# A change to a kernel

A Trainium2 kernel in Tile for eight cores. Each change is traced through the code before it is run; then its result is given, and at the end why.

## The inputs

From the reference program:

~~~python
kernel_name = 'mk_perceiver_d1_seqx_r2_6fbb17'
~~~

The reference program's inputs, by name, type and shape, before any split over the cores:

~~~text
x: bfloat16 [4, 128, 512]
ctx_1024: bfloat16 [4, 2048, 512]
L0_xattn_w_proj: bfloat16 [512, 512]
L0_xattn_b_proj: bfloat16 [512]
L0_attn_norm_w: bfloat16 [512]
L0_attn_W_in: bfloat16 [512, 192]
L0_attn_b_in: bfloat16 [192]
L0_attn_W_x: bfloat16 [64, 64]
L0_attn_b_x: bfloat16 [64]
L0_attn_W_dt: bfloat16 [64, 64]
L0_attn_b_dt: bfloat16 [64]
L0_attn_W_out: bfloat16 [64, 512]
L0_attn_b_out: bfloat16 [512]
L0_ffn_gate_w: bfloat16 [8, 512]
L0_ffn_gate_bias: bfloat16 [8]
L0_ffn_w1: bfloat16 [8, 512, 512]
L0_ffn_w3: bfloat16 [8, 512, 512]
L0_ffn_w2: bfloat16 [8, 512, 512]
L0_ffn_sw1: bfloat16 [1024, 512]
L0_ffn_sw3: bfloat16 [1024, 512]
L0_ffn_sw2: bfloat16 [512, 1024]
~~~

## The kernel

This version passes the check below. Lines that stand in the diff are not repeated here, as marked.

~~~python
import concourse.bass as bass
from concourse import mybir
from concourse.masks import make_identity
BF, F32 = mybir.dt.bfloat16, mybir.dt.float32
AF = mybir.ActivationFunctionType
ALU = mybir.AluOpType
G8 = [list(range(8))]
CB = ("core_a", "core_b")
C8 = ("core_a", "core_b", "hbm")
def input_shard_spec():
    return {
        "x": (CB, None, None),
        "ctx_1024": (CB, None, "hbm"),
        "L0_ffn_w1": (C8, None, None),
        "L0_ffn_w3": (C8, None, None),
        "L0_ffn_w2": (C8, None, None),
        "L0_ffn_sw1": ("hbm", None),
        "L0_ffn_sw3": ("hbm", None),
        "L0_ffn_sw2": (None, "hbm"),
    }
def kernel(tc, ins, outs):
    nc = tc.nc
    x, ctx = ins["x"], ins["ctx_1024"]
    pid = nc.partition_id()
    half = pid % 2
    SC = float(32.0 ** -0.5)
# ... lines 27 to 37 stand in the diff
                                in_=ctx[0, p * 512:(p + 1) * 512, :].rearrange("(c p) d -> p c d", p=128))
        winT = T([128, 1, 512], BF, "winT")
# ... lines 40 to 236 stand in the diff
                        nc.tensor.matmul(ps[:, i, :], lhsT=wT[n][:, c, i * 128:(i + 1) * 128], rhs=x3[:, :, c, :],
                                         start=(c == 0), stop=(c == 3))
            ss = T([128, 4, 128], BF, "ss")
# ... lines 240 to 286 stand in the diff
                                         start=(c == 0), stop=(c == 3))
# ... lines 288 to 318 stand in the diff
~~~

## The check

Each version is built for the chip and then run in the instruction-level simulator with its race detector on. The run must end, and the outputs must be finite and agree with the reference within bounds. A version can fail by a data race, a semaphore race, a deadlock, NaN or inf, wrong values, a read of memory that it has not written, or a refusal by the build. The simulator fills memory that was never written with NaN and refuses most reads of bytes that still belong to an earlier tile. Tile gives a tile its slot at its first write; tiles of one tag take their slots in the order in which the code first writes them, while other ready work may be reordered; a deadlock over slots is found when the kernel is built. The race detector takes semaphore waits and drains, with what follows from them, as order. Queue order serves between TensorE's matmuls and transposes, except in the row-tile case below; on another engine it does not order a compute instruction's write after an earlier compute instruction's read, whatever the distance. It also counts as data races, when nothing orders them, two engines on one PSUM bank and 32-partition quadrant, reads included; two matmuls from different row tiles of one tiling mode into one bank and quadrant; and two Pool instructions in which different Q7 cores both read or both write the same 16 partitions, the cores being counted from each operand's start partition. A wait on an engine's compute instruction covers its earlier compute instructions. Most reads of SBUF or PSUM bytes last written under another tensor's name are refused, padding included.

## Change 1, to the kernel above

~~~diff
--- before.py
+++ after.py
@@ -27,11 +27,16 @@
     with tc.sbuf_pool(name="w", bufs=1) as wp, tc.psum_pool(name="psM", bufs=1) as psM:
         def T(shape, dt, name):
             return wp.tile(shape, dt, name=name)
+        def _rsqrt(nc, out, eps, v, m):
+            nc.gpsimd.tensor_scalar(out, eps, v, None, ALU.add)
+            nc.gpsimd.tensor_tensor(out, out, m, ALU.pow)
+        ident = T([128, 128], BF, "ident")
+        make_identity(nc, ident[:])
         xt = T([128, 512], BF, "xt")
         nc.scalar.dma_start(out=xt[:], in_=x[0, :, :])
         kT = T([128, 2, 2048], BF, "kT")
-        for p in range(4):
-            nc.sync.dma_start_transpose(out=kT[:, :, p * 512:(p + 1) * 512], in_=ctx[0, p * 512:(p + 1) * 512, :])
+        for a, b in ((0, 512), (512, 1024), (1024, 2048)):
+            nc.sync.dma_start_transpose(out=kT[:, :, a:b], in_=ctx[0, a:b, :])
         vn = T([128, 16, 256], BF, "vn")
         for p in range(4):
             nc.gpsimd.dma_start(out=vn[:, 4 * p:4 * p + 4, :],
@@ -40,197 +45,304 @@
         nc.sync.dma_start_transpose(out=winT[:], in_=ins["L0_attn_W_in"][:, 0:128])
         wpT = T([128, 4, 512], BF, "wpT")
         nc.sync.dma_start_transpose(out=wpT[:], in_=ins["L0_xattn_w_proj"][:, :])
-        names = ("sw1", "sw3", "w1", "w3", "w2", "sw2")
         wT = {}
-        for n in names:
+        for n in ("sw1", "sw3", "w1", "w3", "w2", "sw2"):
             wT[n] = T([128, 4, 512], BF, n + "T")
             src = ins["L0_ffn_" + n]
             src = src[0, :, :] if n[0] == "w" else src[:, :]
             nc.sync.dma_start_transpose(out=wT[n][:], in_=src)
-        wg = T([128, 4, 64], BF, "wg")
-        nc.gpsimd.dma_start(out=wg[:], in_=ins["L0_attn_W_in"][:, 128:192].rearrange("(c p) f -> p c f", p=128))
-        wxd = T([128, 64], BF, "wxd")
-        nc.gpsimd.dma_start(out=wxd[0:64, :], in_=ins["L0_attn_W_x"][:, :])
-        nc.gpsimd.dma_start(out=wxd[64:128, :], in_=ins["L0_attn_W_dt"][:, :])
-        wdt0 = T([64, 64], BF, "wdt0")
-        nc.gpsimd.dma_start(out=wdt0[:], in_=ins["L0_attn_W_dt"][:, :])
-        nw = T([128, 4], BF, "nw")
-        nc.gpsimd.dma_start(out=nw[:], in_=ins["L0_attn_norm_w"][:].rearrange("(c p) -> p c", p=128))
-        binc = T([64, 3], BF, "binc")
-        nc.gpsimd.dma_start(out=binc[:], in_=ins["L0_attn_b_in"][:].rearrange("(c p) -> p c", p=64))
-        bxd = T([64, 2], BF, "bxd")
-        nc.gpsimd.dma_start(out=bxd[:, 0:1], in_=ins["L0_attn_b_x"][:].rearrange("(p c) -> p c", c=1))
-        nc.gpsimd.dma_start(out=bxd[:, 1:2], in_=ins["L0_attn_b_dt"][:].rearrange("(p c) -> p c", c=1))
-        wor = T([64, 512], BF, "wor")
-        nc.gpsimd.dma_start(out=wor[:], in_=ins["L0_attn_W_out"][:, :])
-        woA = T([65, 512], BF, "woA")
-        nc.gpsimd.dma_start(out=woA[64:65, :], in_=ins["L0_attn_b_out"][:].rearrange("(o d) -> o d", o=1))
-        gwn = T([8, 512], BF, "gwn")
-        nc.gpsimd.dma_start(out=gwn[:], in_=ins["L0_ffn_gate_w"][:, :])
-        gbb = T([64, 8], BF, "gbb")
-        nc.gpsimd.dma_start(out=gbb[:], in_=ins["L0_ffn_gate_bias"][:].partition_broadcast(64))
-        bpb = T([128, 512], BF, "bpb")
-        nc.gpsimd.dma_start(out=bpb[:], in_=ins["L0_xattn_b_proj"][:].partition_broadcast(128))
-        idd = T([128, 256], BF, "idd")
-        make_identity(nc, idd[:, 0:128])
-        nc.gpsimd.tensor_copy(idd[:, 128:256], idd[:, 0:128])
-        ident = idd[:, 0:128]
-        perm = T([128, 128], BF, "perm")
-        nc.vector.tensor_copy(perm[:], idd[:, bass.ds(half * 64, 128)])
-        eps5 = T([128, 1], F32, "eps5")
-        nc.vector.memset(eps5[:], 1e-5)
-        ec = T([128, 8], F32, "ec")
-        nc.vector.memset(ec[:], 2.718281828459045)
+        epsP = T([128, 2], F32, "epsP")
+        nc.vector.memset(epsP[:, 0:1], 1e-5)
+        nc.vector.memset(epsP[:, 1:2], 1e-13)
         mh = T([128, 2], F32, "mh")
         nc.vector.memset(mh[:], -0.5)
-        va = T([128, 16, 8, 33], BF, "va")
-        nc.gpsimd.memset(va[:, :, :, 32:33], 1.0)
         qbd = T([128, 2, 4, 128], BF, "qbd")
         nc.vector.memset(qbd[:], 0.0)
-        yT = T([65, 128], BF, "yT")
-        nc.vector.memset(yT[64:65, :], 1.0)
+        va = T([128, 16, 8, 33], BF, "va")
+        nc.vector.memset(va[:, :, :, 32:33], 1.0)
         st = T([128, 6], F32, "st")
         mv = T([128, 2], F32, "mv")
         nc.vector.bn_stats(st[:], xt[:])
         nc.vector.bn_aggr(mv[:], st[:])
-        lnv = T([128, 1], F32, "lnv")
-        nc.scalar.activation(lnv[:], mv[:, 1:2], AF.Ln, bias=eps5[:])
         rs = T([128, 1], F32, "rs")
-        nc.scalar.activation(rs[:], lnv[:], AF.Exp, scale=-0.5)
+        _rsqrt(nc, rs[:], epsP[:, 0:1], mv[:, 1:2], mh[:, 0:1])
         xq = T([128, 256], BF, "xq")
         nc.vector.tensor_scalar(xq[:], xt[:, bass.ds(half * 256, 256)], mv[:, 0:1], rs[:], ALU.subtract, ALU.mult)
         for g in range(2):
-            tq = psM.tile([128, 128], BF, name="tq", tag=("m2" if g else "m"))
-            nc.tensor.transpose(tq[:], xq[:, g * 128:(g + 1) * 128], ident)
+            tq = psM.tile([128, 128], BF, name="tq", tag="b%d" % (1 + g))
+            nc.tensor.transpose(tq[:], xq[:, g * 128:(g + 1) * 128], ident[:])
             for h in range(4):
                 eng = nc.vector.tensor_copy if h % 2 else nc.scalar.copy
                 eng(qbd[32 * h:32 * h + 32, g, h, :], tq[32 * h:32 * h + 32, :])
         for p in range(4):
             nc.vector.tensor_copy(va[:, 4 * p:4 * p + 4, :, 0:32],
                                   vn[:, 4 * p:4 * p + 4, :].rearrange("p c (h d) -> p c h d", h=8))
-        with tc.psum_pool(name="psS", bufs=3) as psS:
-            O = psM.tile([128, 8, 33], F32, name="O", tag="m")
+        gq = nc.gpsimd
+        wg = T([128, 4, 64], BF, "wg")
+        gq.dma_start(out=wg[:], in_=ins["L0_attn_W_in"][:, 128:192].rearrange("(c p) f -> p c f", p=128))
+        wxd = T([128, 128], BF, "wxd")
+        nc.vector.memset(wxd[:], 0.0)
+        gq.dma_start(out=wxd[0:64, 0:64], in_=ins["L0_attn_W_x"][:, :])
+        gq.dma_start(out=wxd[64:128, 64:128], in_=ins["L0_attn_W_dt"][:, :])
+        nw = T([128, 4], BF, "nw")
+        gq.dma_start(out=nw[:], in_=ins["L0_attn_norm_w"][:].rearrange("(c p) -> p c", p=128))
+        wpn = T([128, 4, 512], BF, "wpn")
+        gq.dma_start(out=wpn[:], in_=ins["L0_xattn_w_proj"][:, :].rearrange("(c p) e -> p c e", p=128))
+        bpb = T([128, 512], BF, "bpb")
+        gq.dma_start(out=bpb[:], in_=ins["L0_xattn_b_proj"][:].partition_broadcast(128))
+        binu = T([128, 1], BF, "binu")
+        gq.dma_start(out=binu[:], in_=ins["L0_attn_b_in"][0:128].rearrange("(p c) -> p c", c=1))
+        brw = T([1, 192], BF, "brw")
+        gq.dma_start(out=brw[:, 0:64], in_=ins["L0_attn_b_x"][:].rearrange("(o d) -> o d", o=1))
+        gq.dma_start(out=brw[:, 64:128], in_=ins["L0_attn_b_dt"][:].rearrange("(o d) -> o d", o=1))
+        gq.dma_start(out=brw[:, 128:192], in_=ins["L0_attn_b_in"][128:192].rearrange("(o d) -> o d", o=1))
+        wor = T([65, 512], BF, "wor")
+        gq.dma_start(out=wor[0:64, :], in_=ins["L0_attn_W_out"][:, :])
+        gq.dma_start(out=wor[64:65, :], in_=ins["L0_attn_b_out"][:].rearrange("(o d) -> o d", o=1))
+        gwn = T([8, 512], BF, "gwn")
+        gq.dma_start(out=gwn[:], in_=ins["L0_ffn_gate_w"][:, :])
+        gbb = T([128, 8], BF, "gbb")
+        gq.dma_start(out=gbb[:], in_=ins["L0_ffn_gate_bias"][:].partition_broadcast(128))
+        def scores(sc, c, stop=True):
+            for g in range(2):
+                nc.tensor.matmul(sc[:, g * 512:(g + 1) * 512], lhsT=kT[:, g, c * 128:(c + 1) * 128],
+                                 rhs=qbd[:, g, :, :].rearrange("p h t -> p (h t)"), start=True, stop=stop)
+        def pv(O, P, c):
+            for h in range(8):
+                nc.tensor.matmul(O[:, h, :], lhsT=P[:, h * 128:(h + 1) * 128], rhs=va[:, c, h, :],
+                                 start=(c == 0 and h == 0), stop=(c == 15), skip_group_check=True)
+        On = T([128, 8, 32], BF, "On")
+        rec = T([128, 8, 1], F32, "rec")
+        def normalise(O):
+            nc.vector.reciprocal(rec[:], O[:, :, 32:33])
+            nc.vector.tensor_tensor(On[:], O[:, :, 0:32], rec[:].to_broadcast([128, 8, 32]), ALU.mult)
+        with tc.psum_pool(name="psS", bufs=2) as psS:
+            O = psM.tile([128, 8, 33], F32, name="O", tag="b0")
             for c in range(16):
                 sc = psS.tile([128, 1024], F32, name="sc")
-                for g in range(2):
-                    nc.tensor.matmul(sc[:, g * 512:(g + 1) * 512], lhsT=kT[:, g, c * 128:(c + 1) * 128],
-                                     rhs=qbd[:, g, :, :].rearrange("p h t -> p (h t)"), start=True, stop=True)
+                scores(sc, c)
                 P = wp.tile([128, 1024], BF, name="P", bufs=3)
                 nc.scalar.activation(P[:], sc[:], AF.Exp, scale=SC)
-                for h in range(8):
-                    nc.tensor.matmul(O[:, h, :], lhsT=P[:, h * 128:(h + 1) * 128], rhs=va[:, c, h, :],
-                                     start=(c == 0 and h == 0), stop=(c == 15), skip_group_check=True)
-            wf = T([128, 4, 3, 64], BF, "wf")
-            for c in range(4):
-                pu = psM.tile([128, 64], F32, name="pu", tag="m2")
-                nc.tensor.matmul(pu[:], lhsT=winT[0:64, 0, c * 128:(c + 1) * 128], rhs=wxd[0:64, :], start=True, stop=True)
-                nc.vector.tensor_scalar(wf[:, c, 0, :], pu[:], nw[:, c:c + 1], None, ALU.mult)
-                pd = psM.tile([128, 64], F32, name="pd", tag="m2")
-                nc.tensor.matmul(pd[:], lhsT=winT[64:128, 0, c * 128:(c + 1) * 128], rhs=wxd[64:128, :], start=True, stop=True)
-                nc.vector.tensor_scalar(wf[:, c, 1, :], pd[:], nw[:, c:c + 1], None, ALU.mult)
-                nc.vector.tensor_scalar(wf[:, c, 2, :], wg[:, c, :], nw[:, c:c + 1], None, ALU.mult)
-            bc = T([64, 3], F32, "bc")
-            pb = psM.tile([64, 2], F32, name="pb", tag="m2")
-            nc.tensor.matmul(pb[:, 0:1], lhsT=wxd[0:64, :], rhs=binc[:, 0:1], start=True, stop=True)
-            nc.tensor.matmul(pb[:, 1:2], lhsT=wdt0[:], rhs=binc[:, 1:2], start=True, stop=True)
-            nc.vector.tensor_tensor(bc[:, 0:2], pb[:], bxd[:], ALU.add)
-            nc.vector.tensor_scalar(bc[:, 1:2], bc[:, 1:2], 0.5, None, ALU.mult)
-            nc.vector.tensor_scalar(bc[:, 2:3], binc[:, 2:3], 0.5, None, ALU.mult)
-            nc.gpsimd.tensor_scalar(woA[0:64, :], wor[:], 0.25, None, ALU.mult)
+                pv(O, P, c)
+            nrm = T([128, 16, 8], F32, "nrm")
+            for p in range(4):
+                sq = wp.tile([128, 1024], BF, name="sq", bufs=2)
+                vv = vn[:, 4 * p:4 * p + 4, :].rearrange("p c d -> p (c d)")
+                nc.vector.tensor_tensor(sq[:], vv, vv, ALU.mult)
+                nc.vector.tensor_reduce(nrm[:, 4 * p:4 * p + 4, :].rearrange("p c h -> p (c h)"),
+                                        sq[:].rearrange("p (g d) -> p g d", d=32), mybir.AxisListType.X, ALU.add)
+            qs = T([128, 256], BF, "qs")
+            nc.vector.tensor_tensor(qs[:], xq[:], xq[:], ALU.mult)
+            qn = T([128, 8], F32, "qn")
+            nc.vector.tensor_reduce(qn[:], qs[:].rearrange("p (g d) -> p g d", d=32), mybir.AxisListType.X, ALU.add)
+            mxs = T([128, 2], BF, "mxs")
+            nc.vector.reduce_max(mxs[:, 0:1], nrm[:].rearrange("p c h -> p (c h)"), axis=mybir.AxisListType.X)
+            nc.vector.reduce_max(mxs[:, 1:2], qn[:], axis=mybir.AxisListType.X)
+            pg = psM.tile([1, 2, 128], F32, name="pg", tag="b3")
+            for j in range(2):
+                nc.tensor.matmul(pg[:, j, :], lhsT=mxs[:, j:j + 1], rhs=ident[:], start=True, stop=True)
+            g2 = T([1, 2], F32, "g2")
+            nc.vector.reduce_max(g2[:], pg[:], axis=mybir.AxisListType.X)
+            gp = T([1, 1], F32, "gp")
+            nc.vector.tensor_tensor(gp[:], g2[:, 0:1], g2[:, 1:2], ALU.mult)
+            flag = T([1, 1], mybir.dt.int32, "flag")
+            nc.vector.tensor_scalar(flag[:], gp[:], float(32 * 75.0 ** 2), None, ALU.is_le)
+            wf = T([128, 4, 192], BF, "wf")
+            for c in range(4):
+                pu = psM.tile([128, 2, 64], F32, name="pu", tag="b3")
+                nc.tensor.matmul(pu[:].rearrange("p a b -> p (a b)"), lhsT=winT[:, 0, c * 128:(c + 1) * 128], rhs=wxd[:], start=True, stop=True)
+                nc.vector.tensor_scalar(wf[:, c, 0:64], pu[:, 0, :], nw[:, c:c + 1], None, ALU.mult)
+                nc.vector.tensor_scalar(wf[:, c, 64:128], pu[:, 1, :], nw[:, c:c + 1], 0.5, ALU.mult, ALU.mult)
+                nc.vector.tensor_scalar(wf[:, c, 128:192], wg[:, c, :], nw[:, c:c + 1], 0.5, ALU.mult, ALU.mult)
+            on5 = T([128, 128], BF, "on5")
+            nc.vector.memset(on5[:], 1.0 / 512)
+            cm = psM.tile([128, 192], F32, name="cm", tag="b3")
+            for c in range(4):
+                nc.tensor.matmul(cm[:], lhsT=on5[:], rhs=wf[:, c, :], start=(c == 0), stop=(c == 3))
+            cms = T([128, 192], F32, "cms")
+            nc.vector.tensor_copy(cms[:], cm[:])
+            wfc = T([128, 4, 193], BF, "wfc")
+            nc.vector.memset(wfc[:, :, 192:193], 1.0 / 512)
+            nc.vector.tensor_tensor(wfc[:, :, 0:192], wf[:], cms[:].unsqueeze(1).to_broadcast([128, 4, 192]), ALU.subtract)
+            M = T([128, 4, 193], BF, "M")
+            for k in range(4):
+                pm = psM.tile([128, 193], F32, name="pm", tag="b3")
+                for c in range(4):
+                    nc.tensor.matmul(pm[:], lhsT=wpn[:, c, k * 128:(k + 1) * 128], rhs=wfc[:, c, :],
+                                     start=(c == 0), stop=(c == 3))
+                nc.vector.tensor_copy(M[:, k, :], pm[:])
+            bro = psM.tile([1, 2, 64], F32, name="bro", tag="b3")
+            nc.tensor.matmul(bro[:].rearrange("p a b -> p (a b)"), lhsT=binu[:], rhs=wxd[:], start=True, stop=True)
+            brow = T([1, 192], F32, "brow")
+            nc.vector.tensor_tensor(brow[:, 0:128], bro[:].rearrange("p a b -> p (a b)"), brw[:, 0:128], ALU.add)
+            nc.vector.tensor_copy(brow[:, 128:192], brw[:, 128:192])
+            nc.vector.tensor_scalar(brow[:, 64:192], brow[:, 64:192], 0.5, None, ALU.mult)
+            bhl = T([1, 2, 192], BF, "bhl")
+            nc.vector.tensor_copy(bhl[:, 0, :], brow[:])
+            nc.vector.tensor_tensor(bhl[:, 1, :], brow[:], bhl[:, 0, :], ALU.subtract)
+            one = T([1, 128], BF, "one")
+            nc.vector.memset(one[:], 1.0)
             xb = T([128, 512], F32, "xb")
             nc.gpsimd.tensor_tensor(xb[:], xt[:], bpb[:], ALU.add)
+            xbb = T([128, 512], BF, "xbb")
+            xbm = T([128, 1], F32, "xbm")
+            nc.vector.tensor_copy(xbb[:], xb[:])
+            nc.vector.reduce_sum(xbm[:], xb[:], axis=mybir.AxisListType.X)
+            nc.vector.tensor_scalar(xbm[:], xbm[:], 1.0 / 512, None, ALU.mult)
+            xbc = T([128, 512], BF, "xbc")
+            nc.vector.tensor_scalar(xbc[:], xb[:], xbm[:], None, ALU.subtract)
+            wm = T([128, 4], F32, "wm")
+            nc.vector.reduce_sum(wm[:], wpT[:], axis=mybir.AxisListType.X)
+            nc.vector.tensor_scalar(wm[:], wm[:], 1.0 / 512, None, ALU.mult)
+            wpc = T([128, 4, 512], BF, "wpc")
+            for k in range(4):
+                nc.vector.tensor_scalar(wpc[:, k, :], wpT[:, k, :], wm[:, k:k + 1], None, ALU.subtract)
+            xbT = T([128, 4, 128], BF, "xbT")
+            tx = psM.tile([128, 4, 128], BF, name="tx", tag="b3")
+            for c in range(4):
+                nc.tensor.transpose(tx[:, c, :], xbb[:, c * 128:(c + 1) * 128], ident[:])
+            nc.vector.tensor_copy(xbT[:], tx[:])
+            ppre = psM.tile([128, 193], F32, name="ppre", tag="b2")
+            for c in range(4):
+                nc.tensor.matmul(ppre[:], lhsT=xbT[:, c, :], rhs=wfc[:, c, :], start=(c == 0), stop=False, skip_group_check=True)
+            x1c = psM.tile([128, 512], F32, name="x1c", tag="b1")
+            nc.tensor.matmul(x1c[:], lhsT=ident[:], rhs=xbc[:], start=True, stop=False, skip_group_check=True)
+            wos = T([65, 2], F32, "wos")
+            nc.vector.memset(wos[0:64, 1:2], 0.25)
+            nc.vector.memset(wos[64:65, 1:2], 1.0)
+            nc.vector.reduce_sum(wos[:, 0:1], wor[:], axis=mybir.AxisListType.X)
+            nc.vector.tensor_scalar(wos[:, 0:1], wos[:, 0:1], 1.0 / 512, None, ALU.mult)
+            woc = T([65, 513], BF, "woc")
+            nc.vector.tensor_scalar(woc[:, 0:512], wor[:], wos[:, 0:1], wos[:, 1:2], ALU.subtract, ALU.mult)
+            nc.vector.tensor_scalar(woc[:, 512:513], wos[:, 0:1], wos[:, 1:2], None, ALU.mult)
+            yT = T([65, 128], BF, "yT")
+            nc.vector.memset(yT[64:65, :], 1.0)
             gwT = T([128, 4, 8], BF, "gwT")
-            for c in range(4):
-                pg = psM.tile([128, 8], BF, name="pg", tag="m2")
-                nc.tensor.transpose(pg[:], gwn[:, c * 128:(c + 1) * 128], idd[0:8, 0:8])
-                nc.vector.tensor_copy(gwT[:, c, :], pg[:])
-            rec = T([128, 8, 1], F32, "rec")
-            nc.vector.reciprocal(rec[:], O[:, :, 32:33])
-            On = T([128, 8, 32], BF, "On")
-            nc.vector.tensor_tensor(On[:], O[:, :, 0:32], rec[:].to_broadcast([128, 8, 32]), ALU.mult)
-            tO = psM.tile([128, 2, 128], BF, name="tO", tag="m2")
+            pw = psM.tile([128, 4, 8], BF, name="pw", tag="b3")
+            for c in range(4):
+                nc.tensor.transpose(pw[:, c, :], gwn[:, c * 128:(c + 1) * 128], ident[0:8, 0:8])
+            nc.vector.tensor_copy(gwT[:], pw[:])
+            perm = T([128, 128], BF, "perm")
+            nc.vector.tensor_copy(perm[:, 0:64], ident[:, bass.ds(half * 64, 64)])
+            nc.vector.tensor_copy(perm[:, 64:128], ident[:, bass.ds((pid + 1) % 2 * 64, 64)])
+            pz2 = T([128, 2, 128], BF, "pz2")
+            nc.vector.memset(pz2[:], 0.0)
+            nc.vector.tensor_copy(pz2[:, 0, 0:64], perm[:, 0:64])
+            nc.vector.tensor_copy(pz2[:, 1, 64:128], perm[:, 0:64])
+            ec = T([128, 8], F32, "ec")
+            nc.vector.memset(ec[:], 2.718281828459045)
+            normalise(O)
+            safe = nc.values_load(flag[:], min_val=0, max_val=1)
+            with tc.If(safe == 0, preferred_fallthrough_block=False):
+                mxp = T([128, 8, 4], F32, "mxp")
+                for g in range(2):
+                    for h in range(4):
+                        for kc in range(4):
+                            sn = psS.tile([128, 512], F32, name="sn", tag="sc")
+                            nc.tensor.matmul(sn[:], lhsT=qbd[:, g, h, :], rhs=kT[:, g, kc * 512:(kc + 1) * 512], start=True, stop=True)
+                            nc.vector.reduce_max(mxp[:, 4 * g + h, kc:kc + 1], sn[:], axis=mybir.AxisListType.X)
+                mxb = T([128, 8], BF, "mxb")
+                nc.vector.reduce_max(mxb[:], mxp[:], axis=mybir.AxisListType.X)
+                tm = psM.tile([8, 128], BF, name="tm", tag="b3")
+                nc.tensor.transpose(tm[:], mxb[:], ident[:])
+                mxr = T([8, 8, 128], BF, "mxr")
+                nc.vector.tensor_copy(mxr[:, 0, :], tm[:])
+                for h in range(1, 8):
+                    nc.vector.tensor_copy(mxr[:, h, :], mxr[:, 0, :])
+                nc.vector.tensor_tensor(mxr[:], mxr[:], ident[0:8, 0:8].unsqueeze(2).to_broadcast([8, 8, 128]), ALU.mult)
+                neg = T([8, 128], BF, "neg")
+                nc.vector.memset(neg[:], -1.0)
+                O2 = psM.tile([128, 8, 33], F32, name="O2", tag="b0")
+                for c in range(16):
+                    s2 = psS.tile([128, 1024], F32, name="s2", tag="sc")
+                    scores(s2, c, stop=False)
+                    for g in range(2):
+                        nc.tensor.matmul(s2[:, g * 512:(g + 1) * 512], lhsT=neg[:],
+                                         rhs=mxr[:, 4 * g:4 * g + 4, :].rearrange("p h t -> p (h t)"), start=False, stop=True)
+                    P2 = wp.tile([128, 1024], BF, name="P2", bufs=2)
+                    nc.scalar.activation(P2[:], s2[:], AF.Exp, scale=SC)
+                    pv(O2, P2, c)
+                normalise(O2)
+            tO = psM.tile([128, 2, 128], BF, name="tO", tag="b3")
             for j in range(2):
-                nc.tensor.transpose(tO[:, j, :], On[:, 4 * j:4 * j + 4, :].rearrange("p h d -> p (h d)"), ident)
+                nc.tensor.transpose(tO[:, j, :], On[:, 4 * j:4 * j + 4, :].rearrange("p h d -> p (h d)"), ident[:])
             oT = T([128, 256], BF, "oT")
             nc.vector.tensor_copy(oT[:], tO[:].rearrange("p a b -> p (a b)"))
+        def bcast(dst, src, **kw):
+            with tc.collective(replica_groups=G8, shared_outs=[dst], sems=1) as cc:
+                (r,) = cc.sems
+                n = cc.remote_dma_broadcast_einops(dst, src, remote_sem=r, **kw)
+                cc.wait_inc(r, n, acquire=[dst])
         evO = T([128, 8, 256], BF, "evO")
-        with tc.collective(replica_groups=G8, shared_outs=[evO[:]], sems=1) as cc:
-            (r,) = cc.sems
-            n = cc.remote_dma_broadcast_einops(evO[:], oT[:], remote_sem=r, repeat="R p f -> S p R f")
-            cc.wait_inc(r, n, acquire=[evO[:]])
-        with tc.psum_pool(name="psF", bufs=1) as psF:
-            def stats(src, tag):
-                s = T([128, 6], F32, "st" + tag)
-                m = T([128, 2], F32, "mv" + tag)
-                nc.vector.bn_stats(s[:], src)
-                nc.vector.bn_aggr(m[:], s[:])
-                return m
-            pp = psM.tile([128, 512], F32, name="pp", tag="m")
+        bcast(evO[:], oT[:], repeat="R p f -> S p R f")
+        with tc.psum_pool(name="psF", bufs=2) as psF:
+            def oTk(k):
+                return evO[:, bass.ds((pid // 2) * 2 + k // 2, 1), (k % 2) * 128:(k % 2) * 128 + 128].rearrange("p o t -> p (o t)")
             for k in range(4):
-                nc.tensor.matmul(pp[:], lhsT=evO[:, bass.ds((pid // 2) * 2 + k // 2, 1), (k % 2) * 128:(k % 2) * 128 + 128].rearrange("p o t -> p (o t)"),
-                                 rhs=wpT[:, k, :], start=(k == 0), stop=(k == 3))
-            x1 = T([128, 512], F32, "x1")
-            nc.vector.tensor_tensor(x1[:], pp[:], xb[:], ALU.add)
-            m1 = stats(x1[:], "1")
-            ve = T([128, 2], F32, "ve")
-            nc.vector.tensor_scalar(ve[:, 0:1], m1[:, 1:2], 1e-5, None, ALU.add)
-            nc.vector.tensor_scalar(ve[:, 1:2], m1[:, 1:2], 1.0 + 1e-8, 1e-13, ALU.mult, ALU.add)
+                nc.tensor.matmul(x1c[:], lhsT=oTk(k), rhs=wpc[:, k, :], start=False, stop=(k == 3), skip_group_check=True)
+            for k in range(4):
+                nc.tensor.matmul(ppre[:], lhsT=oTk(k), rhs=M[:, k, :], start=False, stop=(k == 3), skip_group_check=True)
+            RS = float(512.0 ** -0.5)
+            junk = T([128, 512], BF, "junk")
+            v1 = T([128, 1], F32, "v1")
+            nc.scalar.activation(junk[:], x1c[:], AF.Square, scale=RS, accum_out=v1[:])
+            x1b = T([128, 512], BF, "x1b")
+            nc.vector.tensor_copy(x1b[:], x1c[:])
             r1 = T([128, 2], F32, "r1")
-            nc.gpsimd.tensor_tensor(r1[:], ve[:], mh[:], ALU.pow)
-            xn = T([128, 512], BF, "xn")
-            nc.vector.tensor_scalar(xn[:], x1[:], m1[:, 0:1], r1[:, 1:2], ALU.subtract, ALU.mult)
-            sA = T([128, 2], F32, "sA")
-            nc.gpsimd.tensor_scalar(sA[:, 0:1], r1[:, 0:1], 1.0, None, ALU.add)
-            nc.gpsimd.tensor_tensor(sA[:, 1:2], m1[:, 0:1], r1[:, 0:1], ALU.mult)
-            nc.gpsimd.tensor_scalar(sA[:, 1:2], sA[:, 1:2], -1.0, None, ALU.mult)
-            xs = T([128, 512], F32, "xs")
-            nc.scalar.activation(xs[:], x1[:], AF.Identity, bias=sA[:, 1:2], scale=sA[:, 0:1])
-            tn = psM.tile([128, 4, 128], BF, name="tn", tag="m2")
-            for c in range(4):
-                nc.tensor.transpose(tn[:, c, :], xn[:, c * 128:(c + 1) * 128], ident)
-            xnT = T([128, 4, 128], BF, "xnT")
-            nc.vector.tensor_copy(xnT[:, 0:2, :], tn[:, 0:2, :])
-            nc.scalar.copy(xnT[:, 2:4, :], tn[:, 2:4, :])
-            pT = psM.tile([64, 3, 128], F32, name="pT", tag="m")
+            _rsqrt(nc, r1[:], epsP[:], v1[:], mh[:, 0:2])
+            pps = T([128, 193], BF, "pps")
+            nc.scalar.copy(pps[:], ppre[:])
+            mo = T([128, 1], F32, "mo")
+            nc.scalar.copy(mo[:], ppre[:, 192:193])
+            dr1 = T([128, 128], BF, "dr1")
+            nc.vector.tensor_scalar(dr1[:], ident[:], r1[:, 1:2], None, ALU.mult)
+            drA = T([128, 128], BF, "drA")
+            nc.vector.scalar_tensor_tensor(drA[:], ident[:], r1[:, 0:1], ident[:], ALU.mult, ALU.add)
+            pT = psM.tile([64, 3, 128], F32, name="pT", tag="b3")
             for s in range(3):
-                for c in range(4):
-                    nc.tensor.matmul(pT[:, s, :], lhsT=wf[:, c, s, :], rhs=xnT[:, c, :], start=(c == 0), stop=(c == 3))
+                for j in range(2):
+                    nc.tensor.matmul(pT[:, s, :], lhsT=bhl[:, j, s * 64:(s + 1) * 64], rhs=one[:], start=(s == 0 and j == 0), stop=False,
+                                     skip_group_check=True)
+            for s in range(3):
+                nc.tensor.matmul(pT[:, s, :], lhsT=pps[:, s * 64:(s + 1) * 64], rhs=dr1[:], start=False, stop=True,
+                                 skip_group_check=True)
             Tt = T([64, 3, 128], F32, "Tt")
-            for s in range(3):
-                nc.scalar.activation(Tt[:, s, :], pT[:, s, :], AF.Tanh, bias=bc[:, s:s + 1], scale=1.0 if s == 0 else 0.5)
+            nc.scalar.activation(Tt[:, 0:2, :], pT[:, 0:2, :], AF.Tanh)
+            nc.scalar.activation(Tt[:, 2, :], pT[:, 2, :], AF.Tanh)
+            aa = T([64, 128], F32, "aa")
+            nc.gpsimd.tensor_scalar(aa[:], Tt[:, 1, :], -0.5, 0.5, ALU.mult, ALU.add)
             b2 = T([64, 128], F32, "b2")
             nc.vector.scalar_tensor_tensor(b2[:], Tt[:, 1, :], 1.0, Tt[:, 0, :], ALU.add, ALU.mult)
-            aa = T([64, 128], F32, "aa")
-            nc.vector.tensor_scalar(aa[:], Tt[:, 1, :], -0.5, 0.5, ALU.mult, ALU.add)
             h2 = T([64, 128], F32, "h2")
             nc.vector.tensor_tensor_scan(h2[:], aa[:], b2[:], 0.0, ALU.mult, ALU.add)
             nc.vector.scalar_tensor_tensor(yT[0:64, :], Tt[:, 2, :], 1.0, h2[:], ALU.add, ALU.mult)
-            po = psM.tile([128, 512], F32, name="po", tag="m2")
-            nc.tensor.matmul(po[:], lhsT=yT[:], rhs=woA[:], start=True, stop=True)
-            x2 = T([128, 512], F32, "x2")
-            nc.vector.tensor_tensor(x2[:], po[:], xs[:], ALU.add)
-            x2b = T([128, 512], BF, "x2b")
-            nc.gpsimd.tensor_copy(x2b[:], x2[:])
-            m2 = stats(x2[:], "2")
-            ve2 = T([128, 1], F32, "ve2")
-            nc.vector.tensor_scalar(ve2[:], m2[:, 1:2], 1e-5, None, ALU.add)
+            x2c = psM.tile([128, 512], F32, name="x2c", tag="b0")
+            nc.tensor.matmul(x2c[:], lhsT=drA[:], rhs=x1b[:], start=True, stop=False)
+            nc.tensor.matmul(x2c[:], lhsT=yT[:], rhs=woc[:, 0:512], start=False, stop=True)
+            pmo = psM.tile([128, 1], F32, name="pmo", tag="b2")
+            nc.tensor.matmul(pmo[:], lhsT=yT[:], rhs=woc[:, 512:513], start=True, stop=True)
+            v2 = T([128, 1], F32, "v2")
+            nc.scalar.activation(junk[:], x2c[:], AF.Square, scale=RS, accum_out=v2[:])
+            x2cb = T([128, 512], BF, "x2cb")
+            nc.vector.tensor_copy(x2cb[:], x2c[:])
             r2 = T([128, 1], F32, "r2")
-            nc.gpsimd.tensor_tensor(r2[:], ve2[:], mh[:, 0:1], ALU.pow)
-            x3n = T([128, 512], BF, "x3n")
-            nc.vector.tensor_scalar(x3n[:], x2[:], m2[:, 0:1], r2[:], ALU.subtract, ALU.mult)
-            t3 = psM.tile([128, 4, 128], BF, name="t3", tag="m")
-            for c in range(4):
-                nc.tensor.transpose(t3[:, c, :], x3n[:, c * 128:(c + 1) * 128], perm[:])
+            _rsqrt(nc, r2[:], epsP[:, 0:1], v2[:], mh[:, 0:1])
+            dr2 = T([128, 128], BF, "dr2")
+            nc.vector.tensor_scalar(dr2[:], perm[:], r2[:], None, ALU.mult)
+            t3 = psM.tile([128, 4, 128], F32, name="t3", tag="b1")
+            for c in range(4):
+                nc.tensor.matmul(t3[:, c, :], lhsT=x2cb[:, c * 128:(c + 1) * 128], rhs=dr2[:], start=True, stop=True)
             x3 = T([128, 2, 4, 64], BF, "x3")
             nc.vector.tensor_copy(x3[:, 0, :, :], t3[:, :, 0:64])
             nc.scalar.copy(x3[:, 1, :, :], t3[:, :, 64:128])
+            mo2 = T([128, 1], F32, "mo2")
+            nc.vector.tensor_tensor(mo2[:], pmo[:], mo[:], ALU.add)
+            x2b = T([128, 512], BF, "x2b")
+            nc.scalar.activation(x2b[:], x2c[:], AF.Identity, bias=mo2[:])
             ev3 = T([128, 8, 256], BF, "ev3")
-            with tc.collective(replica_groups=G8, shared_outs=[ev3[:]], sems=1) as cc:
-                (r,) = cc.sems
-                n = cc.remote_dma_broadcast_einops(ev3[:], x3[:, 0, :, :].rearrange("p c t -> p (c t)"), remote_sem=r, repeat="R p f -> S p R f")
-                cc.wait_inc(r, n, acquire=[ev3[:]])
-            s1 = psF.tile([128, 4, 128], F32, name="s1", tag="a", bufs=2)
-            s3 = psF.tile([128, 4, 128], F32, name="s3", tag="b", bufs=2)
+            bcast(ev3[:], x3[:, 0, :, :].rearrange("p c t -> p (c t)"), repeat="R p f -> S p R f")
+            s1 = psF.tile([128, 4, 128], F32, name="s1", tag="a")
+            s3 = psF.tile([128, 4, 128], F32, name="s3", tag="b")
             for ps, n in ((s1, "sw1"), (s3, "sw3")):
                 for i in range(4):
                     for c in range(4):
@@ -240,47 +352,48 @@
             nc.scalar.activation(ss[:], s1[:], AF.Silu)
             hs = T([128, 4, 128], BF, "hs")
             nc.vector.tensor_tensor(hs[:], s3[:], ss[:], ALU.mult)
-            pz = psF.tile([128, 512], F32, name="pz", tag="y", bufs=2)
+            pz = psM.tile([128, 512], F32, name="pz", tag="b2")
             for i in range(4):
                 nc.tensor.matmul(pz[:], lhsT=hs[:, i, :], rhs=wT["sw2"][:, i, :], start=(i == 0), stop=(i == 3))
-            zo = T([64, 512], BF, "zo")
-            zp = T([64, 512], BF, "zp")
-            nc.scalar.copy(zo[:], pz[0:64, :])
-            nc.vector.tensor_copy(zp[:], pz[64:128, :])
-            evZ = T([64, 8, 512], BF, "evZ")
-            with tc.collective(replica_groups=G8, shared_outs=[evZ[:]], sems=1) as cc:
-                (r,) = cc.sems
-                n = cc.remote_dma_broadcast_einops(evZ[:], zp[:], remote_sem=r, repeat="R p f -> S p R f")
-                cc.wait_inc(r, n, acquire=[evZ[:]])
-            pl = psM.tile([64, 8], F32, name="pl", tag="m2")
-            for c in range(4):
-                nc.tensor.matmul(pl[:], lhsT=x3[:, 0, c, :], rhs=gwT[:, c, :], start=(c == 0), stop=(c == 3))
-            mx = T([64, 1], F32, "mx")
+            zo = T([128, 256], BF, "zo")
+            zp = T([128, 256], BF, "zp")
+            for z, o in ((zp, 64), (zo, 0)):
+                nc.scalar.copy(z[0:64, :], pz[o:o + 64, 0:256])
+                nc.vector.tensor_copy(z[64:128, :], pz[o:o + 64, 256:512])
+            evZ = T([128, 8, 256], BF, "evZ")
+            bcast(evZ[:], zp[:], repeat="R p f -> S p R f")
+            pl = psM.tile([128, 8], F32, name="pl", tag="b3")
+            xd = T([128, 4, 2, 64], BF, "xd")
+            for j in range(2):
+                nc.gpsimd.tensor_copy(xd[:, :, j, :], x3[:, 0, :, :])
+            for c in range(4):
+                nc.tensor.matmul(pl[:], lhsT=xd[:, c, :, :].rearrange("p a b -> p (a b)"), rhs=gwT[:, c, :], start=(c == 0), stop=(c == 3))
+            mx = T([128, 1], F32, "mx")
             nc.vector.reduce_max(mx[:], pl[:], axis=mybir.AxisListType.X)
-            lg = T([64, 8], F32, "lg")
+            lg = T([128, 8], F32, "lg")
             nc.vector.tensor_scalar(lg[:], pl[:], mx[:], None, ALU.subtract)
-            eg = T([64, 8], F32, "eg")
-            nc.gpsimd.tensor_tensor(eg[:], ec[0:64, :], lg[:], ALU.pow)
-            sg = T([64, 1], F32, "sg")
+            eg = T([128, 8], F32, "eg")
+            nc.gpsimd.tensor_tensor(eg[:], ec[:], lg[:], ALU.pow)
+            sg = T([128, 1], F32, "sg")
             nc.vector.reduce_sum(sg[:], eg[:], axis=mybir.AxisListType.X)
-            rg = T([64, 1], F32, "rg")
+            rg = T([128, 1], F32, "rg")
             nc.vector.reciprocal(rg[:], sg[:])
-            sco = T([64, 8], F32, "sco")
+            sco = T([128, 8], F32, "sco")
             nc.vector.tensor_scalar(sco[:], eg[:], rg[:], None, ALU.mult)
-            sb = T([64, 8], F32, "sb")
+            sb = T([128, 8], F32, "sb")
             nc.vector.tensor_tensor(sb[:], sco[:], gbb[:], ALU.add)
-            top = T([64, 8], F32, "top")
+            top = T([128, 8], F32, "top")
             nc.vector.max(top[:], sb[:])
-            gt = T([64, 8], F32, "gt")
+            gt = T([128, 8], F32, "gt")
             nc.vector.scalar_tensor_tensor(gt[:], sb[:], top[:, 1:2], sco[:], ALU.is_ge, ALU.mult)
-            dg = T([64, 8, 64], BF, "dg")
-            nc.vector.tensor_tensor(dg[:], idd[0:64, 0:64].unsqueeze(1).to_broadcast([64, 8, 64]),
-                                    gt[:].unsqueeze(2).to_broadcast([64, 8, 64]), ALU.mult)
+            dg = T([128, 8, 128], BF, "dg")
+            for r in range(8):
+                nc.vector.tensor_scalar(dg[:, r, :], ident[:], gt[:, r:r + 1], None, ALU.mult)
             hT = T([128, 4, 512], BF, "hT")
             e3 = ev3[:].rearrange("p r (c t) -> p r c t", c=4)
             for i in range(4):
-                h1 = psF.tile([128, 512], F32, name="h1", tag="a", bufs=2)
-                h3 = psF.tile([128, 512], F32, name="h3", tag="b", bufs=2)
+                h1 = psF.tile([128, 512], F32, name="h1", tag="a")
+                h3 = psF.tile([128, 512], F32, name="h3", tag="b")
                 for ps, n in ((h1, "w1"), (h3, "w3")):
                     for c in range(4):
                         nc.tensor.matmul(ps[:], lhsT=wT[n][:, c, i * 128:(i + 1) * 128], rhs=e3[:, :, c, :],
@@ -288,31 +401,28 @@
                 sl = wp.tile([128, 512], BF, name="sl", bufs=2)
                 nc.scalar.activation(sl[:], h1[:], AF.Silu)
                 nc.vector.tensor_tensor(hT[:, i, :], h3[:], sl[:], ALU.mult)
-            ysb = T([64, 8, 512], BF, "ysb")
+            pf = psM.tile([128, 256], F32, name="pf", tag="b0")
+            nc.tensor.matmul(pf[:], lhsT=pz2[:, 0, :], rhs=x2b[:, 0:256], start=True, stop=False)
+            nc.tensor.matmul(pf[:], lhsT=pz2[:, 1, :], rhs=x2b[:, 256:512], start=False, stop=False)
+            nc.tensor.matmul(pf[:], lhsT=ident[:], rhs=zo[:], start=False, stop=False)
+            nc.tensor.matmul(pf[:], lhsT=ident[:],
+                             rhs=evZ[:, bass.ds((pid // 2) * 2 + (pid + 1) % 2, 1), :].rearrange("p o d -> p (o d)"), start=False, stop=False)
+            ysb = T([128, 8, 256], BF, "ysb")
             for k in range(4):
-                py = psF.tile([128, 512], F32, name="py", tag="y", bufs=2)
+                py = psM.tile([128, 512], F32, name="py", tag="b%d" % (1 + k % 2))
                 for i in range(4):
                     nc.tensor.matmul(py[:], lhsT=hT[:, i, k * 128:(k + 1) * 128], rhs=wT["w2"][:, i, :], start=(i == 0), stop=(i == 3))
-                nc.scalar.copy(ysb[:, 2 * k, :], py[0:64, :])
-                nc.vector.tensor_copy(ysb[:, 2 * k + 1, :], py[64:128, :])
-            yr = T([64, 8, 512], BF, "yr")
-            with tc.collective(replica_groups=G8, shared_outs=[yr[:]], sems=1) as cc:
-                (r,) = cc.sems
-                n = cc.remote_dma_broadcast_einops(yr[:], ysb[:], remote_sem=r, rearrange="R p S f -> S p R f")
-                cc.wait_inc(r, n, acquire=[yr[:]])
-            pf = psM.tile([64, 512], F32, name="pf", tag="m")
-            nc.tensor.matmul(pf[:], lhsT=perm[:, 0:64], rhs=x2b[:], start=True, stop=False)
-            nc.tensor.matmul(pf[:], lhsT=idd[0:64, 0:64], rhs=zo[:], start=False, stop=False)
-            nc.tensor.matmul(pf[:], lhsT=idd[0:64, 0:64],
-                             rhs=evZ[:, bass.ds((pid // 2) * 2 + (pid + 1) % 2, 1), :].rearrange("p o d -> p (o d)"), start=False, stop=False)
+                for j in range(2):
+                    nc.scalar.copy(ysb[0:64, 2 * k + j, :], py[64 * j:64 * j + 64, 0:256])
+                    nc.vector.tensor_copy(ysb[64:128, 2 * k + j, :], py[64 * j:64 * j + 64, 256:512])
+            yr = T([128, 8, 256], BF, "yr")
+            bcast(yr[:], ysb[:], rearrange="R p S f -> S p R f")
             for k in range(8):
                 nc.tensor.matmul(pf[:], lhsT=dg[:, k, :], rhs=yr[:, k, :], start=False, stop=(k == 7))
-            ob = T([64, 512], BF, "ob")
-            nc.vector.tensor_copy(ob[:, 0:256], pf[:, 0:256])
-            nc.scalar.copy(ob[:, 256:512], pf[:, 256:512])
-            evF = T([64, 8, 512], BF, "evF")
-            with tc.collective(replica_groups=G8, shared_outs=[evF[:]], sems=1) as cc:
-                (r,) = cc.sems
-                n = cc.remote_dma_broadcast_einops(evF[:], ob[:], remote_sem=r, repeat="R p f -> S p R f")
-                cc.wait_inc(r, n, acquire=[evF[:]])
-            nc.sync.dma_start(out=outs[0][:, :, :].flatten().rearrange("(r p d) -> p r d", r=8, p=64), in_=evF[:])
+            ob = T([128, 256], BF, "ob")
+            nc.vector.tensor_copy(ob[:], pf[:])
+            evF = T([128, 8, 256], BF, "evF")
+            bcast(evF[:], ob[:], repeat="R p f -> S p R f")
+            ov = outs[0][:, :, :].rearrange("b (h t) (e d) -> e t (b h) d", h=2, e=2)
+            for e in range(2):
+                nc.sync.dma_start(out=ov[e], in_=evF[64 * e:64 * e + 64, :, :])
~~~

### Trace

1. Inventory in diff order.
- Head: adds `_rsqrt` on Pool, moves `ident` first, and cuts the `kT` transposes from four to three.
- Setup: `idd`, `eps5`, `woA`, `binc`, `bxd` and `wdt0` go. `epsP`, a zero-padded `wxd` [128,128], `brw`, `wpn` and a 65-row `wor` come.
- Attention: `psS` has bufs=2, `psM` has tags b0 to b3, and there is a norm bound `flag` with a `tc.If` fallback.
- Prologue algebra: `wfc`, `M`, `wpc`, `xbc`, `woc`; `ppre` and `x1c` are opened early.
- After the first exchange: `x1c`, `ppre`, `pT`, `x2c`, `pmo`, `t3`.
- Gate, experts, output: half-width 128-partition layouts, `xd`, `dg`, `pz2`, `pf`, and two output DMAs.

2. PSUM space. Does it fit in 8 banks? Tags b0 to b3 with bufs=1 hold one bank each: the largest tiles are `x1c`, `x2c`, `t3` and `py`, at 512 fp32 = 2 KiB. `sc` is 1024 fp32 = 2 banks, twice, so 4. The sum is 8. Later `psF` has tags a and b, 2 slots each, again 4, after `psS` closes. It fits exactly.

3. Slot order. First writes per tag are:
- b0: O, O2, x2c, pf.
- b1: tq, x1c, t3, py0, py2.
- b2: tq, ppre, pmo, pz, py1, py3.
- b3: pg, four pu, cm, four pm, bro, tx, pw, tm, tO, pT, pl.

Does any tile need a later one of its own tag? `x1c` stays open from before the If to the `wpc` matmuls, and nothing else on b1 comes between. `ppre` is read by `pps` and `mo` before `pmo`; `pmo` is read by `mo2` before `pz`; `x2c` is read by Square, `x2cb` and `x2b` before `pf`. `t3` waits for Square and `x1b`, which depend on no later b1 tile. No cycle is seen.

4. Open groups. Can another `start=True` clear the bits of `x1c` or `ppre`? The Trainium skill's PSUM page limits the clear to the bank and quadrants written, and each has its bank alone. Within `pT`, only s=0, j=0 starts: it clears the bank over 64 partitions. Then s=0, j=1 adds, s=1, j=0 finds clear bits and overwrites, j=1 adds, and s=2 does likewise. The three `pps` matmuls add. Each `t3` slice is a single starting matmul, so a later clear harms no data already complete. In `s2`, g=0 and g=1 are separate banks, and the `neg` matmul adds.

5. Row tiles. Formerly `winT[64:128]` gave a second row tile. Now `lhsT=winT[:, 0, ...]` with the block-diagonal `wxd` uses K=128. The K=1, 8 and 65 operands all start at partition 0. There are no two different row tiles in one bank.

6. First reads. Is any byte unwritten? `wxd` is fully zeroed before two DMAs fill its diagonal blocks, and Tile orders those overlaps. `wor` rows 0-63 and 64 both come by DMA. `wos` column 1 is filled by two memsets, column 0 by the sum. `yT` has row 64 from memset and rows 0-63 from the scan product. `wfc` column 192 is a memset, 0:192 the subtraction. `brow` 0:128 and 128:192 are both written before the 0.5 scale. `pz2` is zeroed first. `perm` halves come from `ident[:, half*64]` and `(pid + 1) % 2 * 64`, so for half=1 the columns are 64-127 then 0-63, the former wrapped window. `zo` and `zp` get rows 0-63 from ACT and 64-127 from DVE.

7. Algebra to `x2`. `wpT[:, k, :]` minus its row mean, plus `xbc`, gives x1 minus its mean, and Square with scale 512^-0.5 sums to the variance. `wfc` subtracts the 512-row mean (`on5` = 1/512 over four chunks), so x1·wfc equals (x1−mean)·wf. `M` for k sums `wpn[:, c, k*128...]` over output rows, giving W-transposed times `wfc`, rows indexed by input, as `oTk(k)` needs. Column 192 gives the mean, kept in `mo`.

The 0.5 formerly inside Tanh now sits in `wf` 64:192 and `brow` 64:192; s=0 has none. `drA` is diag(1+r), matching `x1 + (x1-m)*r`. `woc` carries 0.25 on 64 rows and 1 on the bias row. `mo2` restores the mean in `x2b`. The dropped factor 1+1e-8 is below fp32 resolution, and 1e-13 remains in `epsP`.

8. Rounding. Could the bf16 forms of `x1b`, `drA`, `dr2` and `x2cb` break the bounds? Each costs about 2^-9 relative. `dr2` scales all logits of a token alike. A near-tied top-2 choice could flip, but the earlier `x3n` was bf16 too. This stays a small open risk.

9. The guard. `nrm` and `qn` sum 32 squares per head in fp32; `pg` moves the two maxima to partition 0. `gp <= 32*75^2` bounds the scaled score by 75; exp(75) ≈ 4e32, times 2048 about 8e35, under the fp32 limit. The bf16 outputs `mxs` and `mxb` are max reductions, so no low-precision sum; every add reduction writes fp32. In the branch, `mxr` is masked by the 8×8 identity, so -1 times it subtracts head h's maximum per token. `On` is rewritten there, and `tO` reads it after. How the builder treats slots released around an If is not printed, though O's reads end at `normalise(O)` before it.

10. Engine legality. Pool's `_rsqrt` takes `epsP`, `mv`/`v1`/`v2` and `mh`, all SBUF. The `xd` copies read `x3`, and `aa` reads `Tt`, also SBUF. All Pool operands start at partition 0, so no partition changes core. DVE ops have at most one PSUM tensor: `mo2` uses `pmo` with `mo`, `normalise` uses O with `rec`. Two-input DVE ops in SBUF start in quadrant 0. Cross-partition copies such as `z[64:128]` from `pz[0:64]` are single-input. ACT and DVE both read `pz`, `py` and `t3`; Tile serializes engines within one bank.

11. Transposes. All stay on `nc.sync`, one stream. The last is 1024×256, as many elements as the 512×512 weight transposes; out is [128,2,1024] into `kT[:, :, 1024:2048]`. Ranges 0-512-1024-2048 cover every key.

12. Gate and output. `xd` repeats 64 tokens, so `pl` rows t and 64+t agree and `gt` serves both column halves. For k=0, `ysb` slot 0 takes `py` rows 0-63, slot 1 rows 64-127; k=3 fills slots 6 and 7. `pf` row t holds columns 0:256 and row 64+t columns 256:512: `pz2`, `zo`, `evZ` and `yr` all use this layout. It starts once and stops at k=7, while `py` uses b1 and b2. The `ov[e]` shape [64,8,256] matches `evF[64*e:64*e+64]`, and (b h) equals the old rank r, since b steps 128 rows and h 64.

13. SBUF. Large buffers (24 KiB weights, 8 KiB each for `kT`, `vn` and `va`, a dozen of 4 KiB, P/P2/sq about 14 KiB) total roughly 120 KiB, far below 208.

14. Weighing. No certain fault was met. The riskiest new access is the long-lived `x1c` in b1 across the If, closed by `tag="b1"` having no other writer until `t3`. Remaining doubt lies in the builder's handling of the If and in bf16 rounding before the top-2 choice. The forecast is that the check will be passed.

Verdict before the run: it passes the check (chance of passing: 80 in 100).

### Result

The version passed the check.

## Why change 1 passed

A near version failed with a data race:

~~~text
concourse.bass_interp.WorkerRaceCondition: Worker process crashed during simulation: 1 (exit code 1), 2 (exit code 1), 3 (exit code 1), 4 (exit code 1), 5 (exit code 1), 6 (exit code 1), 7 (exit code 1), 8 (exit code 1)
[cut]
~~~

From that version to this one:

~~~diff
--- before.py
+++ after.py
@@ -81,7 +81,8 @@
         wg = T([128, 4, 64], BF, "wg")
         gq.dma_start(out=wg[:], in_=ins["L0_attn_W_in"][:, 128:192].rearrange("(c p) f -> p c f", p=128))
-        wxd = T([128, 64], BF, "wxd")
-        gq.dma_start(out=wxd[0:64, :], in_=ins["L0_attn_W_x"][:, :])
-        gq.dma_start(out=wxd[64:128, :], in_=ins["L0_attn_W_dt"][:, :])
+        wxd = T([128, 128], BF, "wxd")
+        nc.vector.memset(wxd[:], 0.0)
+        gq.dma_start(out=wxd[0:64, 0:64], in_=ins["L0_attn_W_x"][:, :])
+        gq.dma_start(out=wxd[64:128, 64:128], in_=ins["L0_attn_W_dt"][:, :])
         nw = T([128, 4], BF, "nw")
         gq.dma_start(out=nw[:], in_=ins["L0_attn_norm_w"][:].rearrange("(c p) -> p c", p=128))
@@ -150,7 +151,5 @@
             for c in range(4):
                 pu = psM.tile([128, 2, 64], F32, name="pu", tag="b3")
-                for j in range(2):
-                    nc.tensor.matmul(pu[:, j, :], lhsT=winT[64 * j:64 * j + 64, 0, c * 128:(c + 1) * 128],
-                                     rhs=wxd[64 * j:64 * j + 64, :], start=True, stop=True)
+                nc.tensor.matmul(pu[:].rearrange("p a b -> p (a b)"), lhsT=winT[:, 0, c * 128:(c + 1) * 128], rhs=wxd[:], start=True, stop=True)
                 nc.vector.tensor_scalar(wf[:, c, 0:64], pu[:, 0, :], nw[:, c:c + 1], None, ALU.mult)
                 nc.vector.tensor_scalar(wf[:, c, 64:128], pu[:, 1, :], nw[:, c:c + 1], 0.5, ALU.mult, ALU.mult)
@@ -174,6 +173,5 @@
                 nc.vector.tensor_copy(M[:, k, :], pm[:])
             bro = psM.tile([1, 2, 64], F32, name="bro", tag="b3")
-            for j in range(2):
-                nc.tensor.matmul(bro[:, j, :], lhsT=binu[64 * j:64 * j + 64, :], rhs=wxd[64 * j:64 * j + 64, :], start=True, stop=True)
+            nc.tensor.matmul(bro[:].rearrange("p a b -> p (a b)"), lhsT=binu[:], rhs=wxd[:], start=True, stop=True)
             brow = T([1, 192], F32, "brow")
             nc.vector.tensor_tensor(brow[:, 0:128], bro[:].rearrange("p a b -> p (a b)"), brw[:, 0:128], ALU.add)
~~~

The weak place is the product that fills `pu`, and its twin `bro`. In the near version each tile took two matmuls, `lhsT=winT[64 * j:64 * j + 64, 0, ...]` or `binu[64 * j:64 * j + 64, :]` with `rhs=wxd[64 * j:64 * j + 64, :]`. Operands at partitions 0 and 64 make two row tiles of one tiling mode. Both wrote one PSUM bank and the same quadrants, with no wait between. Queue order does not cover that pair: the check counts it as a data race, and the Trainium skill's PSUM page says software must synchronize such row tiles.

The message says only `WorkerRaceCondition` in eight workers and names no pair; these being the only lines that differ, the race lies in `pu`, `bro` or both, and which of them was reported is not shown.

This version zeroes `wxd`, places `W_x` and `W_dt` as diagonal blocks, and issues one matmul over all 128 partitions, `lhsT=winT[:, 0, ...]` and `lhsT=binu[:]`. One row tile remains, and the zero blocks keep the two products apart.

The earlier kernel also used `winT[64:128, ...]`, but into `pd`, a tile separate from `pu` on the single-slot tag `"m2"`, so the read of `pu` stood between. Its bias products in `pb` both started at partition 0, through `wdt0`.

On a chip. No chip run of this version is shown, and a pass in the simulator leaves that open.

The trace in hindsight. The forecast was right. Step 5 decided it: it names `winT[64:128]` as a second row tile and the block-diagonal `wxd` with K=128 as what removes it, though it does not name `bro`. Step 13 is false in "a dozen of 4 KiB": apart from the weights there are ten (`wpT`, `wpn`, `wpc`, `evO`, `ev3`, `evZ`, `hT`, `ysb`, `yr`, `evF`). The sizes that step lists add to 110 KiB, not 120, and all tiles of the pool together come to a little under 150, still below 208. Step 2's list of the largest one-bank tiles leaves out `pz`, which is also 512 fp32. The verdict does not move. Step 14 put the risk in `x1c` rather than here. Step 9 left the builder's handling of slots around the If open; the pass settles that it builds. Step 8's doubt about rounding is settled for the check's inputs only.

To carry over. When matmuls whose operands start at different partitions, such as 0 and 64, are gathered into one PSUM tile, check for two row tiles writing one bank and quadrant; a zero-padded block-diagonal operand with one full-height matmul leaves a single row tile.
